# A change to a kernel

A Trainium2 kernel in raw Bass. Each change is traced through the code before it is run; then its result is given, and at the end why.

## The inputs

From the reference program:

~~~python
kernel_name = 'mk_flamingo_gated_d1_seqx_r8_34ac9a'
~~~

The reference program's inputs, by name, type and shape:

~~~text
x: float32 [16, 128, 256]
ctx_2048: float32 [16, 128, 256]
g_xattn: float32 [1]
g_ffn: float32 [1]
L0_xattn_ssm_kernel: float32 [16, 256]
L0_xattn_D: float32 [16]
L0_ffn_w_norm: float32 [256]
L0_ffn_w_router: float32 [256, 32]
L0_ffn_w_gate: float32 [32, 256, 176]
L0_ffn_w_up: float32 [32, 256, 176]
L0_ffn_w_down: float32 [32, 176, 256]
L0_ffn_sw_gate: float32 [256, 704]
L0_ffn_sw_up: float32 [256, 704]
L0_ffn_sw_down: float32 [704, 256]
L0_ffn_w_shared_gate: float32 [256, 1]
~~~

## The kernel

This version passes the check below. Parts that the changes do not touch are left out, as marked.

~~~python
from contextlib import ExitStack
import concourse.bass as bass
from concourse import mybir
F32 = mybir.dt.float32
F32R = mybir.dt.float32r
BF16 = mybir.dt.bfloat16
U32 = mybir.dt.uint32
ALU = mybir.AluOpType
ACT = mybir.ActivationFunctionType
AX = mybir.AxisListType
P = 128
B, S, L = 16, 128, 256
HD = 8
H = S // HD
G, GB = 4, 4
NP_ = H // 2
E, K, F = 32, 4, 176
FC = F // 2
CAP = 128
FS = 704
NF = FS // P
FR = FS - NF * P
NJ = NF + 1
UNITS = NJ + GB
ROW = L + E + 1
NR = E + 1
ACCR = B * S + CAP
KPAD = 384
KVR = 8
HPARTS = 4
NPRE, NW, NX, NO = 5, 16, 8, 8
CLOSE, TAIL = 24, 2
FAR = 1.0e6
LN_EPS, RMS_EPS = 1e-5, 1e-6
UNITS_AT = {(1, 6): [0], (1, 7): [1],
            (2, 0): [2], (2, 1): [3], (2, 2): [4], (2, 3): [5], (2, 4): [6], (2, 5): [7], (2, 6): [8], (2, 7): [9, 10],
            (3, 0): [11], (3, 1): [12], (3, 2): [13], (3, 3): [14], (3, 4): [15, 16], (3, 5): [17], (3, 6): [18], (3, 7): [19, 20]}
UNITS_LATE = range(21, 34)
UNITS_EXPERT = range(34, 40)
def flamingo_block(nc, x, ctx_in, g_xattn, g_ffn, ssm_kernel, ssm_D, w_norm, w_router, w_gate, w_up,
                   w_down, sw_gate, sw_up, sw_down, w_shared_gate, out):
    scratch_k = nc.dram_tensor("taps", [H, KPAD], F32).ap()
    buf = nc.dram_tensor("dispatched", [E * CAP, ROW], F32).ap()
    accs = [nc.dram_tensor(f"expert_sum{i}", [ACCR, L], F32).ap() for i in range(3)]
    with ExitStack() as stack:
        def sb(name, shape, dt=F32):
            return stack.enter_context(nc.sbuf_tensor(name, shape, dt))
        def ps(name, shape):
            return stack.enter_context(nc.psum_tensor(name, shape, F32))
        def sem(name):
            return stack.enter_context(nc.semaphore(name))
        def f32(ap):
            return ap.bitcast(F32)
        def parts(whole, sizes):
            at, got = 0, []
            for n in sizes:
                got.append(whole[:, at:at + n])
                at += n
            return got
        x_sb = sb("x_sb", [P, B, L])
        WGU, WD = 2 * 2 * F, 2 * L
        WSLOT = WGU + WD
        c_sizes = [H * L, 2 * NP_ * 16 * HD, 2 * NP_ * 16 * HD, KVR * 16 * 48, 2 * 16 * HD * HD, 2 * 2 * GB * S, GB * L, GB * L]
        e_sizes = [(NW - NPRE) * WSLOT, NX * ROW, NO * L, 2 * F, 2 * F, 2 * 2 * CAP, 2 * 2 * CAP]
        arena = sb("arena", [P, max(sum(c_sizes), sum(e_sizes))])
        c = parts(arena, c_sizes)
        TT = c[0].rearrange("m (h l) -> m h l", h=H)
# ... lines 68 to 70 left out
        Z = c[4].rearrange("l (a e j i) -> l a e j i", a=2, e=16, j=HD)
# ... lines 72 to 76 left out
        c = parts(arena, e_sizes)
        pre = sb("first_slots", [P, NPRE * WSLOT])
        slots = [pre[:, e * WSLOT:(e + 1) * WSLOT] for e in range(NPRE)]
        slots += [c[0][:, e * WSLOT:(e + 1) * WSLOT] for e in range(NW - NPRE)]
        wgu = [w[:, 0:WGU].rearrange("p (w c f) -> p w c f", w=2, c=2) for w in slots]
        wd = [w[0:FC, WGU:].rearrange("p (c f) -> p c f", c=2) for w in slots]
        xe = c[1].rearrange("p (e r) -> p e r", e=NX)
        ye = c[2].rearrange("p (e l) -> p e l", e=NO)
        sge = c[3].rearrange("p (e f) -> p e f", e=2)
        ae = c[4].rearrange("p (e f) -> p e f", e=2)
        aeT = c[5][0:FC].rearrange("p (e c n) -> p e c n", e=2, c=2)
        xeT = c[6].rearrange("p (e c n) -> p e c n", e=2, c=2)
        s_sizes = [NJ * GB * S, 2 * GB * S, 2 * 2 * GB * S, 2 * 2 * GB * S, 2 * 2 * FS, 2 * 2 * FS]
        with nc.sbuf_tensor("shared", [P, sum(s_sizes)], F32) as shared:
            pass
        LO, HI = 0, 1
        act = sb("act", [P, NJ, GB * S])
        silu_s = sb("silu", [P, 2, GB * S])
        xnT = [sb("xnT_" + n, [P, 2, 2, GB * S], F32R) for n in ("low", "high")]
        swgu = [sb("swgu_" + n, [P, 2, 2 * FS], F32R) for n in ("low", "high")]
        swgu_raw = parts(shared, s_sizes)[4].rearrange("p (c f) -> p c f", c=2)
        sums = [shared[:, i * B * L:(i + 1) * B * L].rearrange("p (i b l) -> p i b l", i=2 * G, b=2) for i in range(3)]
        xnT_f = sb("xnT", [P, 2, GB * S])
        swd = sb("swd", [P, NJ, L])
        wr = sb("wr", [P, 2, NR])
        rows = sb("rows", [P, 2, GB, ROW])
        wsg = sb("wsg", [P, 2])
        wn = sb("wn", [P, 2])
        ident = sb("ident", [P, P])
        tri = sb("tri", [P, P], BF16)
        ones = sb("ones", [P, P], BF16)
        iota_e = sb("iota_e", [P, E])
        slot0 = sb("slot0", [P, E])
        limit = sb("limit", [P, E])
        tok = sb("tok", [P, B])
        d_sb = sb("d_sb", [H, 1])
        gates = sb("gates", [P, 2])
        tg = sb("tg", [P, 2])
        neg_half = sb("neg_half", [P, 2 * GB])
        zrow = sb("zrow", [P, ROW])
        st6 = sb("st6", [P, GB, 6])
        mvq = sb("mvq", [P, GB, 2])
        vq = sb("vq", [P, GB])
        rq = sb("rq", [P, GB])
        nbq = sb("nbq", [P, 2, GB])
        rqs = sb("rqs", [P, 2, GB])
        sx6 = sb("sx6", [P, GB, 6])
        mv = sb("mv", [P, GB, 2])
        vs = sb("vs", [P, 2, GB])
        rs = sb("rs", [P, 2, GB])
        nb1 = sb("nb1", [P, GB])
        ba = sb("ba", [P, GB])
        bb = sb("bb", [P, GB])
        lg = sb("lg", [P, GB, NR])
        mx = sb("mx", [P, GB, 8])
        ix = sb("ix", [P, GB, 8], U32)
        ixf = sb("ixf", [P, GB, 8])
        nmx = sb("nmx", [P, GB])
        ex = sb("ex", [P, GB, E])
        esum = sb("esum", [P, GB])
        ez = sb("ez", [P, GB])
        sgf = sb("sgf", [P, G, GB])
        oh = sb("oh", [P, GB, K, E])
        M = sb("M", [P, GB, E], BF16)
        carry = sb("carry", [P, E])
        rk = sb("rk", [P, GB, E])
        ge = sb("ge", [P, GB, E])
        pk = sb("pk", [P, GB, K, E])
        dst = sb("dst", [P, GB, K])
        dsu = sb("dsu", [P, 2, GB * K], U32)
        ide = sb("ide", [P, NO], U32)
        Y = ps("Y", [P, 4, 512])
        pg = ps("pg", [P, 512])
        pu = ps("pu", [P, 512])
        pd = ps("pd", [P, 512])
        pm = ps("pm", [P, 512])
        first_banks = [pg, pu, pd, pm]
        def k_bank(g, b):
            return first_banks[b] if g == 0 else pd[:, 0:2 * P]
        def q_bank(g, b):
            return Y[:, b] if g == 0 else pd[:, 2 * P:4 * P]
        def late_bank(t, half):
            return pd if t == G - 1 and half else pm
        def down_out(b):
            return (pg, pu)[b % 2][:, 0:L]
        def gu_out(e):
            return Y[:, e % 2, 0:2 * F]
        def xt_out(e):
            return Y[:, 2, 0:2 * CAP]
        def at_out(e):
            return pm[0:FC, 0:2 * CAP]
        def y_out(e):
            return (pd[:], Y[:, 3])[e % 2][:, 0:L]
        names = """ker_in k_zero taps_ready taps_out gate_in wr_in wn_in wr_ready sw_in swd_in w_high w_low
            buf_init acc_init z_ready ident_ready consts out_done tanh_done
            stats_ready rq_ready nbq_ready q_ready k_tr q_tr k_evac q_evac kv_ready conv_done y_used o_ready
            oT_done x1_half x1_ready powed nb_ready coef_ready xn_ready base_ready xn_tr xnT_f xnT_high xnT_low
            lg_done topk_ready ix_done exp_done m_ready rank_done rank_used dst_ready rows_ready
            gate_done up_done silu_done act_ready down_done down_used dve pool
            e_tr e_xT e_gu e_silu e_act e_atr e_aT e_y e_yout fin_add""".split()
        s = {n: sem(n) for n in names}
        x_sem = [sem(f"x_in{g}") for g in range(G)]
        ctx_sem = [sem(f"ctx_in{i}") for i in range(GB)]
        disp_sem = [sem(f"dispatched{t}") for t in range(G)]
        hankel_sem = [sem(f"hankel_in{i}") for i in range(HPARTS)]
        gu_sem = [sem(f"gate_up_weights_in{i}") for i in range(NW)]
        wd_sem = [sem(f"down_weights_in{i}") for i in range(NW)]
        xe_sem = [sem(f"xe_in{i}") for i in range(NX)]
        add_sem = [sem(f"added{i}") for i in range(3)]
        fin_sem = [[sem(f"sum{a}_in{i}") for i in range(2 * G)] for a in range(3)]
        def sum_of(e):
            if e < CLOSE:
                return e % 3
            return e % 2 if e < E - TAIL else 0
        def adds_before(e):
            return 16 * sum(sum_of(i) == sum_of(e) for i in range(e))
        def all_added(a):
            return 16 * sum(sum_of(e) == a for e in range(E))
        def load_x(eng, g):
            eng.dma_start(x_sb[:, GB * g:GB * g + GB, :],
                          x[GB * g:GB * g + GB].rearrange("b s l -> s b l")).then_inc(x_sem[g], 16)
        def load_ctx(eng, t):
            eng.dma_start(ctx_st[:, t % GB, :], ctx_in[t]).then_inc(ctx_sem[t % GB], 16)
        block = stack.enter_context(nc.Block())
        @block.sync
        def _(sp):
# ... lines 203 to 213 left out
            def more_ctx(g):
                for t in range(GB * g, GB * g + GB):
                    sp.wait_ge(s["k_tr"], t - GB + 1)
                    load_ctx(sp, t)
# ... lines 218 to 231 left out
            sp.dma_start(buf.rearrange("(e p) r -> p e r", p=P),
                         zrow[:].rearrange("p (o r) -> p o r", o=1).broadcast_to([P, E, ROW])).then_inc(s["buf_init"], 16)
            more_ctx(2)
            sp.dma_start(swd[:, 0:NF, :], sw_down[0:NF * P, :].rearrange("(j p) l -> p j l", p=P)).then_inc(s["swd_in"], 16)
            sp.dma_start(swd[0:FR, NF, :], sw_down[NF * P:FS, :]).then_inc(s["swd_in"], 16)
            def weights(e):
                w = e % NW
                for j, src in enumerate((w_gate, w_up)):
                    sp.dma_start(wgu[w][:, j], src[e].rearrange("(p c) f -> p c f", c=2)).then_inc(gu_sem[w], 16)
                sp.dma_start(wd[w], w_down[e].rearrange("(p c) f -> p c f", c=2)).then_inc(wd_sem[w], 16)
            for a in accs:
                sp.dma_start(a.rearrange("(n p) l -> p n l", p=P),
                             zrow[:, 0:L].rearrange("p (o r) -> p o r", o=1).broadcast_to([P, ACCR // P, L])).then_inc(s["acc_init"], 16)
            for e in range(NPRE):
                weights(e)
            more_ctx(3)
            sp.wait_ge(s["conv_done"], NP_ * G)
            sp.wait_ge(s["o_ready"], NP_ * G)
            sp.wait_ge(s["oT_done"], 2 * G)
            for e in range(NPRE, NW):
                weights(e)
            def load_xe(e):
                sp.dma_start(xe[:, e % NX, :], buf[e * CAP:(e + 1) * CAP, :]).then_inc(xe_sem[e % NX], 16)
            for t in range(G):
                sp.wait_ge(disp_sem[t], 16 * GB * K)
            for e in range(NX):
                load_xe(e)
            PACE = [e + 3 * e // 4 for e in range(E - NW)]
            for e in range(E):
                for j in range(E - NW):
                    if PACE[j] == e:
                        sp.wait_ge(s["e_y"], e + 1)
                        weights(j + NW)
                if e + NX < E:
                    sp.wait_ge(s["e_yout"], e + 1)
                    load_xe(e + NX)
            def load_sum(a):
                sp.wait_ge(add_sem[a], all_added(a))
                for i in range(2 * G):
                    sp.dma_start(sums[a][:, i], accs[a][i * 2 * P:(i + 1) * 2 * P, :].rearrange("(b p) l -> p b l", p=P)
                                 ).then_inc(fin_sem[a][i], 16)
            sp.wait_ge(s["down_used"], GB * G)
            load_sum(2)
            load_sum(1)
            load_sum(0)
            for i in range(2 * G):
                sp.wait_ge(s["fin_add"], i + 1)
                sp.dma_start(out[2 * i:2 * i + 2].rearrange("b s l -> s b l"), x_sb[:, 2 * i:2 * i + 2, :]).then_inc(s["out_done"], 16)
            sp.wait_ge(s["out_done"], 16 * 2 * G)
        @block.gpsimd
        def _(pool):
            n = [0]
            def link(ins):
                n[0] += 1
                ins.then_inc(s["pool"], 1)
                pool.wait_ge(s["pool"], n[0])
            pool.memset(kp[:, L:KPAD], 0.0).then_inc(s["k_zero"], 1)
            link(pool.memset(ident[:], 0.0))
            pool.affine_select(out=ident[:], in_=ident[:], compare_op=ALU.not_equal, fill=1.0, base=0,
                               pattern=[[-1, P]], channel_multiplier=1).then_inc(s["ident_ready"], 1)
            link(pool.memset(neg_half[:], -0.5))
            last_slot = pool.to_reg(E * CAP - 1)
            last_row = pool.to_reg(ACCR - 1)
            link(pool.memset(zrow[:], 0.0))
            link(pool.iota(ide[:, 0:1], pattern=[[0, 1]], base=B * S, channel_multiplier=1))
            pool.tensor_copy(zrow[:, ROW - 1:ROW], ide[:, 0:1]).then_inc(s["z_ready"], 1)
            def query_pow(g):
                pool.wait_ge(s["stats_ready"], g + 1)
                pool.tensor_tensor(rq[:], vq[:], neg_half[:, 0:GB], ALU.pow).then_inc(s["rq_ready"], 1)
            def products(g, p):
                pool.wait_ge(s["k_evac"], GB * (g + 1))
                if g:
                    pool.wait_ge(s["conv_done"], NP_ * (g - 1) + p + 1)
                k = kT[:, g % 2, p]
                o = kv[:, p % KVR].rearrange("m e (a r t) -> m e a r t", a=3, r=4)
                for blk, (lo, hi) in enumerate(((0, 0), (0, 4), (4, 4))):
                    i0 = k[:, :, lo:lo + 4].rearrange("m e (r t) -> m e r t", t=1).broadcast_to([P, 16, 4, 4])
                    i1 = k[:, :, hi:hi + 4].rearrange("m e (t r) -> m e t r", t=1).broadcast_to([P, 16, 4, 4])
                    ins = pool.tensor_tensor(o[:, :, blk], i0, i1, ALU.mult)
                ins.then_inc(s["kv_ready"], 1)
            def send(t, i):
                if i == 0:
                    pool.wait_ge(s["buf_init"], 16)
                    pool.wait_ge(s["dst_ready"], t + 1)
                    pool.wait_ge(s["rows_ready"], t + 1)
                    pool.wait_ge(s["xn_ready"], t + 1)
                for j in range(2 * i, 2 * i + 2):
                    pool.indirect_dma_start(buf, bass.IndirectOffsetOnAxis(ap=dsu[:, t % 2, j:j + 1], axis=0),
                                            rows[:, t % 2, j // K, :], None, bounds_check=last_slot, oob_is_err=False
                                            ).then_inc(disp_sem[t], 16)
            def token_pow(t):
                pool.wait_ge(s["x1_ready"], t + 1)
                pool.tensor_tensor(rs[:].rearrange("p a b -> p (a b)"), vs[:].rearrange("p a b -> p (a b)"), neg_half[:],
                                   ALU.pow).then_inc(s["powed"], 1)
            def xn_low(t, c):
                pool.wait_ge(s["xnT_high"], 2 * t + c + 1)
                pool.tensor_tensor(xnT[LO][:, t % 2, c], xnT_f[:, c], f32(xnT[HI][:, t % 2, c]), ALU.subtract
                                   ).then_inc(s["xnT_low"], 1)
            query_pow(0)
            products(0, 0)
            products(0, 1)
            link(pool.memset(ones[:], 1.0))
            link(pool.affine_select(out=tri[:], in_=ones[:], compare_op=ALU.is_gt, fill=0.0, base=0,
                                    pattern=[[1, P]], channel_multiplier=-1))
            query_pow(1)
            products(0, 2)
            link(pool.iota(iota_e[:], pattern=[[1, E]], base=0, channel_multiplier=0, allow_small_or_imprecise_dtypes=True))
            link(pool.iota(slot0[:], pattern=[[CAP, E]], base=0, channel_multiplier=0, allow_small_or_imprecise_dtypes=True))
            link(pool.iota(limit[:], pattern=[[CAP, E]], base=CAP, channel_multiplier=0, allow_small_or_imprecise_dtypes=True))
            link(pool.iota(tok[:], pattern=[[S, B]], base=0, channel_multiplier=1, allow_small_or_imprecise_dtypes=True))
            link(pool.tensor_copy(carry[:], slot0[:]))
            pool.sem_inc(s["consts"], 1)
            for p in range(3, NP_):
                products(0, p)
            for c in range(2):
                pool.wait_ge(s["w_high"], c + 1)
                pool.tensor_tensor(swgu[LO][:, c], swgu_raw[:, c], f32(swgu[HI][:, c]), ALU.subtract).then_inc(s["w_low"], 1)
            query_pow(2)
            for p in range(4):
# ... lines 351 to 378 left out
            for e in range(E):
                a = sum_of(e)
                pool.wait_ge(s["e_yout"], e + 1)
                if adds_before(e):
                    pool.wait_ge(add_sem[a], adds_before(e))
                pool.indirect_dma_start(accs[a], bass.IndirectOffsetOnAxis(ap=ide[:, e % NO:e % NO + 1], axis=0),
                                        ye[:, e % NO, :], None, compute_op=ALU.add, bounds_check=last_row
                                        ).then_inc(add_sem[a], 16)
        @block.scalar
        def _(act_e):
# ... lines 389 to 391 left out
            def k_evac(g, b):
                act_e.wait_ge(s["k_tr"] if g == 0 else s["q_tr"], GB * g + b + 1)
                if g >= 2:
                    act_e.wait_ge(s["kv_ready"], NP_ * (g - 1))
                act_e.activation(kT[:, g % 2].rearrange("m p (c b h) i -> m c p b (h i)", c=2, b=GB)[:, :, :, b],
                                 k_bank(g, b)[:, 0:2 * P].rearrange("m (c p r) -> m c p r", c=2, p=NP_), ACT.Copy
                                 ).then_inc(s["k_evac"], 1)
            def q_evac(g, b):
                act_e.wait_ge(s["q_tr"], GB * g + b + 1)
                if g >= 2:
                    act_e.wait_ge(s["y_used"], NP_ * (g - 1))
                act_e.activation(qT[:, g % 2].rearrange("m p (h c b) i -> m c (p h) b i", c=2, b=GB)[:, :, :, b],
                                 q_bank(g, b)[:, 0:2 * P].rearrange("m (c h i) -> m c h i", c=2, i=HD), ACT.Copy
                                 ).then_inc(s["q_evac"], 1)
            def query(g, b):
                act_e.wait_ge(s["nbq_ready"], g)
                act_e.wait_ge(s["q_tr"], GB * (g - 1) + b + 1)
                act_e.activation(q_st[:, b].rearrange("p (c l) -> p c l", c=2)[:, :, ::-1],
                                 x_sb[:, GB * g + b].rearrange("p (c l) -> p c l", c=2), ACT.Identity,
                                 bias=nbq[:, g % 2, b:b + 1], scale=rqs[:, g % 2, b:b + 1]).then_inc(s["q_ready"], 1)
            def silu(n):
                gs, j = n // UNITS, n % UNITS
                if j >= NJ:
                    return
                k = NJ * gs + j
                act_e.wait_ge(s["gate_done"], k + 1)
                if k >= 2:
                    act_e.wait_ge(s["act_ready"], k - 1)
                if j < NF:
                    ins = act_e.activation(silu_s[:, k % 2], pg[:], ACT.Silu)
                else:
                    ins = act_e.activation(silu_s[P - FR:P, k % 2], pg[0:FR, :], ACT.Silu)
                ins.then_inc(s["silu_done"], 1)
            def token_rows(t):
                act_e.wait_ge(s["nb_ready"], t + 1)
                if t >= 2:
                    act_e.wait_ge(disp_sem[t - 2], 16 * GB * K)
                for b in range(GB):
                    ins = act_e.activation(rows[:, t % 2, b, 0:L], x_sb[:, GB * t + b], ACT.Identity,
                                           bias=nb1[:, b:b + 1], scale=rs[:, 1, b:b + 1])
                ins.then_inc(s["xn_ready"], 1)
            def xn_evac(t, c):
                act_e.wait_ge(s["xn_tr"], 2 * t + c + 1)
                if t:
                    act_e.wait_ge(s["lg_done"], t)
                    act_e.wait_ge(s["xnT_low"], 2 * t)
                act_e.activation(xnT_f[:, c], late_bank(t, c)[:], ACT.Copy, scale=wn[:, c:c + 1]).then_inc(s["xnT_f"], 1)
            def xn_high(t, c):
                act_e.wait_ge(s["xnT_f"], 2 * t + c + 1)
                if t >= 2:
                    act_e.wait_ge(s["gate_done"], NJ * (t - 1))
                act_e.activation(xnT[HI][:, t % 2, c], xnT_f[:, c], ACT.Copy).then_inc(s["xnT_high"], 1)
            def exps(t):
                act_e.wait_ge(s["topk_ready"], t + 1)
                for b in range(GB):
                    act_e.activation(ex[:, b, :], lg[:, b, 0:E], ACT.Exp, bias=nmx[:, b:b + 1], accum_out=esum[:, b:b + 1])
                act_e.activation(ez[:], lg[:, :, E], ACT.Exp, scale=-1.0).then_inc(s["exp_done"], 1)
            def base_rows(t):
                act_e.wait_ge(s["coef_ready"], t + 1)
                act_e.wait_ge(s["xn_ready"], t + 1)
                for b in range(GB):
                    xb = x_sb[:, GB * t + b]
                    ins = act_e.activation(xb, xb, ACT.Identity, bias=bb[:, b:b + 1], scale=ba[:, b:b + 1])
                ins.then_inc(s["base_ready"], 1)
# ... lines 456 to 461 left out
            act_e.wait_ge(s["wr_in"], 32)
            act_e.activation(wr[:, :, E], wsg[:], ACT.Copy).then_inc(s["wr_ready"], 1)
            act_e.wait_ge(s["wn_in"], 16)
            for b in range(GB):
# ... lines 466 to 470 left out
            for c in range(2):
                act_e.activation(swgu[HI][:, c], swgu_raw[:, c], ACT.Copy).then_inc(s["w_high"], 1)
            for g in range(1, G):
                t = g - 1
# ... lines 475 to 486 left out
                        xn_evac(t, 1)
                        for c in range(2):
                            xn_high(t, c)
                    if p == 4:
                        exps(t)
                    if p == 5:
                        base_rows(t)
            t = G - 1
            late = iter(UNITS_LATE)
            silu(next(late))
            silu(next(late))
            token_rows(t)
            silu(next(late))
            xn_evac(t, 0)
            xn_evac(t, 1)
            for c in range(2):
                xn_high(t, c)
            silu(next(late))
            silu(next(late))
            exps(t)
            base_rows(t)
            for n in late:
                silu(n)
            def e_xT(e):
                act_e.wait_ge(s["e_tr"], e + 1)
                if e >= 2:
                    act_e.wait_ge(s["e_gu"], e - 1)
                for c in range(2):
                    ins = act_e.activation(xeT[:, e % 2, c, :], xt_out(e)[:, c * P:(c + 1) * P], ACT.Copy, scale=wn[:, c:c + 1])
                ins.then_inc(s["e_xT"], 1)
            def e_silu(e):
                act_e.wait_ge(s["e_gu"], e + 1)
                if e >= 2:
                    act_e.wait_ge(s["e_act"], e - 1)
                act_e.activation(sge[:, e % 2, :], gu_out(e)[:, 0:F], ACT.Silu).then_inc(s["e_silu"], 1)
            e_xT(0)
            e_xT(1)
            for e in range(E):
                e_silu(e)
                if e + 2 < E:
                    e_xT(e + 2)
                if 1 <= e <= len(UNITS_EXPERT):
                    silu(UNITS_EXPERT[e - 1])
        @block.vector
        def _(dve):
            n = [0]
            def mark(ins):
                n[0] += 1
                ins.then_inc(s["dve"], 1)
                return n[0]
            def after(k):
                dve.wait_ge(s["dve"], k)
            def link(ins):
                after(mark(ins))
            def x_tile(g, b):
                return x_sb[:, GB * g + b]
            dve.wait_ge(s["ker_in"], 32)
            link(dve.tensor_copy(kp[:, 0:L], k_raw[:, ::-1]))
            dve.wait_ge(s["k_zero"], 1)
            dve.tensor_tensor(kp[:, L - 1:L], kp[:, L - 1:L], d_sb[:], ALU.add).then_inc(s["taps_ready"], 1)
            def q_stats(g):
                dve.wait_ge(x_sem[g], 16)
                for b in range(GB):
                    ins = dve.bn_stats(st6[:, b, :], x_tile(g, b))
                link(ins)
                for b in range(GB):
                    ins = dve.bn_aggr(mvq[:, b, :], st6[:, b, :])
                link(ins)
                if g:
                    dve.wait_ge(s["rq_ready"], g)
                dve.tensor_scalar(vq[:], mvq[:, :, 1], LN_EPS, None, ALU.add).then_inc(s["stats_ready"], 1)
            def q_coef(g):
                dve.wait_ge(s["rq_ready"], g + 1)
                if g >= 3:
                    dve.wait_ge(s["q_ready"], GB * (g - 1))
                dve.tensor_copy(rqs[:, g % 2], rq[:])
                dve.scalar_tensor_tensor(out=nbq[:, g % 2], in0=mvq[:, :, 0], scalar=-1.0, in1=rq[:], op0=ALU.mult, op1=ALU.mult
                                         ).then_inc(s["nbq_ready"], 1)
            q_stats(0)
            dve.wait_ge(s["rq_ready"], 1)
            for b in range(GB):
                dve.tensor_scalar(q_st[:, b].rearrange("p (c l) -> p c l", c=2)[:, :, ::-1],
                                  x_tile(0, b).rearrange("p (c l) -> p c l", c=2), mvq[:, b, 0:1], rq[:, b:b + 1],
                                  ALU.subtract, ALU.mult).then_inc(s["q_ready"], 1)
            q_stats(1)
            def mult(g, p):
                k = NP_ * g + p
                dve.wait_ge(s["conv_done"], k + 1)
# ... lines 575 to 582 left out
                z = Z[:, p % 2]
                dve.tensor_tensor(z[:, :, 0:4, 0:4], y[:, :, 0], qs[0].broadcast_to([P, 16, 4, 4]), ALU.mult)
                dve.tensor_tensor(z[:, :, 4:8, 0:4], y[:, :, 1].rearrange("l e r t -> l e t r"),
                                  qs[0].broadcast_to([P, 16, 4, 4]), ALU.mult)
                dve.tensor_tensor(z[:, :, :, 4:8], y[:, :, 1:3].rearrange("l e a r t -> l e (a r) t"),
                                  qs[1].broadcast_to([P, 16, 8, 4]), ALU.mult).then_inc(s["y_used"], 1)
            def reduce(g, p):
                k = NP_ * g + p
                dve.wait_ge(s["y_used"], k + 1)
                if g >= 2:
                    dve.wait_ge(s["oT_done"], 2 * (g - 1))
                dve.tensor_reduce(oT[:, g % 2, :, 2 * HD * p:2 * HD * (p + 1)].rearrange("l e (a j) -> l a e j", a=2),
                                  Z[:, p % 2].rearrange("l (a e) j t -> l a e j t", a=2), AX.X, ALU.add).then_inc(s["o_ready"], 1)
            def use(n):
                gs, j = n // UNITS, n % UNITS
                k = NJ * gs + j
                if j < NJ:
                    dve.wait_ge(s["silu_done"], k + 1)
                    if j < NF:
                        dve.wait_ge(s["up_done"], NF * gs + j + 1)
                        ins = dve.tensor_tensor(act[:, j, :], silu_s[:, k % 2], pu[:], ALU.mult)
                    else:
                        ins = dve.tensor_tensor(act[0:FR, j, :], silu_s[P - FR:P, k % 2], pg[P - FR:P, :], ALU.mult)
                    ins.then_inc(s["act_ready"], 1)
                else:
# ... lines 608 to 610 left out
                    dve.scalar_tensor_tensor(out=x_tile(gs, b), in0=down_out(b), scalar=sgf[:, gs, b:b + 1], in1=x_tile(gs, b),
                                             op0=ALU.mult, op1=ALU.add).then_inc(s["down_used"], 1)
            x1_mark, sgf_mark = {}, {}
            def x1(t, half):
                dve.wait_ge(s["oT_done"], 2 * t + half + 1)
                if t == 0 and half == 0:
                    dve.wait_ge(s["tanh_done"], 1)
                o = late_bank(t, half)[:].rearrange("p (b c l) -> p b c l", b=2, c=2)
                for i in range(2):
                    xt = x_tile(t, 2 * half + i).rearrange("p (c l) -> p c l", c=2)
                    ins = dve.scalar_tensor_tensor(out=xt, in0=o[:, i, :, ::-1], scalar=tg[:, 0:1], in1=xt,
                                                   op0=ALU.mult, op1=ALU.add)
                ins.then_inc(s["x1_half"], 1)
            def token_stats(t):
                dve.wait_ge(s["x1_half"], 2 * t + 2)
                for b in range(GB):
                    ins = dve.bn_stats(sx6[:, b, :], x_tile(t, b))
                x1_mark[t] = mark(ins)
            def token_vars(t):
                after(x1_mark[t])
                if t:
                    dve.wait_ge(s["coef_ready"], t)
                for b in range(GB):
                    ins = dve.bn_aggr(mv[:, b, :], sx6[:, b, :])
                link(ins)
                if t:
                    dve.wait_ge(s["powed"], t)
                dve.tensor_scalar(vs[:, 1], mv[:, :, 1], 1.0 + RMS_EPS, RMS_EPS * LN_EPS, ALU.mult, ALU.add)
                dve.tensor_scalar(vs[:, 0], mv[:, :, 1], LN_EPS, None, ALU.add).then_inc(s["x1_ready"], 1)
            def token_shift(t):
                dve.wait_ge(s["powed"], t + 1)
                if t:
                    dve.wait_ge(s["xn_ready"], t)
                dve.scalar_tensor_tensor(out=nb1[:], in0=mv[:, :, 0], scalar=-1.0, in1=rs[:, 1], op0=ALU.mult, op1=ALU.mult
                                         ).then_inc(s["nb_ready"], 1)
            def token_coef(t):
                if t:
                    dve.wait_ge(s["base_ready"], t)
                link(dve.tensor_scalar(ba[:], rs[:, 0], tg[:, 1:2], None, ALU.mult))
                link(dve.scalar_tensor_tensor(out=bb[:], in0=mv[:, :, 0], scalar=-1.0, in1=ba[:], op0=ALU.mult, op1=ALU.mult))
                dve.tensor_scalar(ba[:], ba[:], 1.0, None, ALU.add).then_inc(s["coef_ready"], 1)
            def top(t):
                dve.wait_ge(s["lg_done"], t + 1)
                if t:
                    dve.wait_ge(s["exp_done"], t)
                link(dve.tensor_copy(lg[:], pm[:, 0:GB * NR].rearrange("p (b n) -> p b n", b=GB)))
                for b in range(GB):
                    ins = dve.max(mx[:, b, :], lg[:, b, 0:E])
                link(ins)
                dve.tensor_scalar(nmx[:], mx[:, :, 0], -1.0, None, ALU.mult).then_inc(s["topk_ready"], 1)
            def top_masks(t):
                for b in range(GB):
                    ins = dve.max_index(ix[:, b, :], mx[:, b, :], lg[:, b, 0:E])
                ins.then_inc(s["ix_done"], 1)
                dve.wait_ge(s["ix_done"], t + 1)
                link(dve.tensor_copy(ixf[:], ix[:]))
                link(dve.tensor_tensor(oh[:], iota_e[:].rearrange("p (a b e) -> p a b e", a=1, b=1).broadcast_to([P, GB, K, E]),
                                       ixf[:, :, 0:K].rearrange("p b (k e) -> p b k e", e=1).broadcast_to([P, GB, K, E]),
                                       ALU.is_equal))
                if t:
                    dve.wait_ge(s["rank_done"], t)
                with nc.allow_low_precision(reason="sums of zeros and at most one 1"):
                    dve.tensor_reduce(M[:], oh[:].rearrange("p b k e -> p b e k"), AX.X, ALU.add).then_inc(s["m_ready"], 1)
            def token_gates(t):
                dve.wait_ge(s["exp_done"], t + 1)
                if t >= 2:
                    dve.wait_ge(disp_sem[t - 2], 16 * GB * K)
                k = mark(dve.reciprocal(esum[:], esum[:]))
                dve.tensor_copy(rows[:, t % 2, :, L + E], tok[:, GB * t:GB * t + GB])
                j = mark(dve.tensor_scalar(ez[:], ez[:], 1.0, None, ALU.add))
                after(k)
                k = mark(dve.tensor_scalar(esum[:], esum[:], tg[:, 1:2], None, ALU.mult))
                after(j)
                j = mark(dve.reciprocal(ez[:], ez[:]))
                after(k)
                dve.tensor_tensor(rows[:, t % 2, :, L:L + E], ex[:],
                                  esum[:].rearrange("p (b e) -> p b e", e=1).broadcast_to([P, GB, E]), ALU.mult
                                  ).then_inc(s["rows_ready"], 1)
                after(j)
                sgf_mark[t] = mark(dve.tensor_scalar(sgf[:, t], ez[:], tg[:, 1:2], None, ALU.mult))
            def token_slots(t):
                dve.wait_ge(s["rank_done"], t + 1)
                first = carry[:].rearrange("p (b e) -> p b e", b=1).broadcast_to([P, GB, E])
                link(dve.tensor_tensor(rk[:], pm[:, 0:GB * E].rearrange("p (b e) -> p b e", b=GB), first, ALU.add))
                link(dve.tensor_tensor(ge[:], rk[:], limit[:].rearrange("p (b e) -> p b e", b=1).broadcast_to([P, GB, E]), ALU.is_ge))
                dve.tensor_tensor(carry[:], carry[:], pm[:, GB * E:(GB + 1) * E], ALU.add).then_inc(s["rank_used"], 1)
                link(dve.scalar_tensor_tensor(out=rk[:], in0=ge[:], scalar=FAR, in1=rk[:], op0=ALU.mult, op1=ALU.add))
                link(dve.tensor_tensor(pk[:], oh[:], rk[:].rearrange("p b (k e) -> p b k e", k=1).broadcast_to([P, GB, K, E]), ALU.mult))
                link(dve.tensor_reduce(dst[:], pk[:], AX.X, ALU.add))
                if t >= 2:
                    dve.wait_ge(disp_sem[t - 2], 16 * GB * K)
                dve.tensor_copy(dsu[:, t % 2], dst[:].rearrange("p b k -> p (b k)")).then_inc(s["dst_ready"], 1)
            for p in range(NP_):
                mult(0, p)
                if p == 1:
                    q_coef(1)
                if p == 6:
                    q_stats(2)
                reduce(0, p)
            q_coef(2)
            dve.wait_ge(s["consts"], 1)
            waiting = []
            for g in range(1, G):
                t = g - 1
                for p in range(NP_):
                    mult(g, p)
                    if p == 0:
                        x1(t, 0)
                    if p == 1:
                        token_stats(t)
                    if p == 2:
                        token_shift(t)
                    if p == 4:
                        top(t)
                    if p == 5:
# ... lines 726 to 759 left out
            use(next(late))
            top(t)
            top_masks(t)
            use(next(late))
            use(next(late))
            token_slots(t)
            token_gates(t)
            for k in late:
                use(k)
            def e_act(e):
                dve.wait_ge(s["e_silu"], e + 1)
                if e >= 2:
                    dve.wait_ge(s["e_atr"], e - 1)
                dve.tensor_tensor(ae[:, e % 2, :], sge[:, e % 2, :], gu_out(e)[:, F:2 * F], ALU.mult).then_inc(s["e_act"], 1)
            def e_aT(e):
                dve.wait_ge(s["e_atr"], e + 1)
                if e >= 2:
                    dve.wait_ge(s["e_y"], e - 1)
                dve.tensor_copy(aeT[:, e % 2], at_out(e).rearrange("f (c n) -> f c n", c=2)).then_inc(s["e_aT"], 1)
            def e_yout(e):
                if e >= NO:
                    dve.wait_ge(add_sem[sum_of(e - NO)], adds_before(e - NO) + 16)
                dve.wait_ge(s["e_y"], e + 1)
                dve.tensor_copy(ide[:, e % NO:e % NO + 1], xe[:, e % NX, ROW - 1:ROW])
                dve.tensor_scalar(ye[:, e % NO, :], y_out(e), xe[:, e % NX, L + e:L + e + 1], None, ALU.mult
                                  ).then_inc(s["e_yout"], 1)
            e_act(0)
            e_act(1)
            e_aT(0)
            for e in range(E):
                if e + 2 < E:
                    e_act(e + 2)
                if e + 1 < E:
                    e_aT(e + 1)
                e_yout(e)
                if e < len(UNITS_EXPERT):
                    use(UNITS_EXPERT[e])
            def add_sum(a, i):
                dve.wait_ge(fin_sem[a][i], 16)
                xs = x_sb[:, 2 * i:2 * i + 2, :]
                return dve.tensor_tensor(xs, xs, sums[a][:, i], ALU.add)
            for a in (2, 1):
                for i in range(2 * G):
                    ins = add_sum(a, i)
                link(ins)
            for i in range(2 * G):
                add_sum(0, i).then_inc(s["fin_add"], 1)
        @block.tensor
        def _(pe):
            def k_tr(g, b):
                pe.wait_ge(ctx_sem[b], 16 * (g + 1))
                if g:
                    pe.wait_ge(s["q_evac"], GB * g + b)
                for c in range(2):
                    ins = pe.transpose(k_bank(g, b)[:, c * P:(c + 1) * P], ctx_st[:, b, c * P:(c + 1) * P], ident[:])
                ins.then_inc(s["k_tr"], 1)
            def q_tr(g, b):
                pe.wait_ge(s["q_ready"], GB * g + b + 1)
                for c in range(2):
                    ins = pe.transpose(q_bank(g, b)[:, c * P:(c + 1) * P], q_st[:, b, c * P:(c + 1) * P], ident[:])
                ins.then_inc(s["q_tr"], 1)
# ... lines 821 to 837 left out
            PARTS = ((HI, HI), (HI, LO), (LO, HI))
            def split_product(out_, gs, col):
                n = len(PARTS) * 2
                for k in range(n):
                    c = k // len(PARTS)
                    a, b = PARTS[k % len(PARTS)]
                    ins = pe.matmul(out_, swgu[a][:, c, col:col + P], xnT[b][:, gs % 2, c, :], start=(k == 0), stop=(k == n - 1))
                return ins
# ... lines 846 to 859 left out
            def down(gs, b):
                if b == 0:
                    pe.wait_ge(s["swd_in"], 32)
                    pe.wait_ge(s["act_ready"], NJ * gs + NJ)
                if b >= 2:
                    pe.wait_ge(s["down_used"], GB * gs + b - 1)
                for j in range(NJ):
                    w = min(P, FS - j * P)
                    ins = pe.matmul(down_out(b), act[0:w, j, b * S:(b + 1) * S], swd[0:w, j, :], start=(j == 0), stop=(j == NJ - 1))
                ins.then_inc(s["down_done"], 1)
            def unit(n):
                gs, j = n // UNITS, n % UNITS
                if j < NJ:
                    gate_up(gs, j)
                else:
                    down(gs, j - NJ)
            def out_tr(t, half):
                pe.wait_ge(s["o_ready"], NP_ * t + NP_)
                if half and late_bank(t, half) is pm:
                    pe.wait_ge(s["x1_half"], 2 * t + 1)
                if t and half == 0:
                    pe.wait_ge(s["rank_used"], t)
                for i in range(2):
                    for c in range(2):
                        ins = pe.transpose(late_bank(t, half)[:, (2 * i + c) * P:(2 * i + c + 1) * P],
                                           oT[:, t % 2, c * GB + 2 * half + i, :], ident[:])
                ins.then_inc(s["oT_done"], 1)
            def xn_transposes(t, c):
                pe.wait_ge(s["xn_ready"], t + 1)
                if c and late_bank(t, c) is pm:
                    pe.wait_ge(s["xnT_f"], 2 * t + 1)
                for b in range(GB):
                    ins = pe.transpose(late_bank(t, c)[:, b * S:(b + 1) * S], rows[:, t % 2, b, c:L:2], ident[:])
                ins.then_inc(s["xn_tr"], 1)
            def logits(t):
                pe.wait_ge(s["wr_ready"], 1)
                pe.wait_ge(s["xnT_f"], 2 * t + 2)
                for b in range(GB):
                    for c in range(2):
                        ins = pe.matmul(pm[:, b * NR:(b + 1) * NR], xnT_f[:, c, b * S:(b + 1) * S], wr[:, c, :],
                                        start=(c == 0), stop=(c == 1))
                ins.then_inc(s["lg_done"], 1)
            def rank(t):
                pe.wait_ge(s["consts"], 1)
                pe.wait_ge(s["m_ready"], t + 1)
                for b in range(GB):
                    o = pm[:, b * E:(b + 1) * E]
                    pe.matmul(o, tri[:], M[:, b, :], start=True, stop=(b == 0))
                    for a in range(b):
                        pe.matmul(o, ones[:], M[:, a, :], start=False, stop=(a == b - 1))
                for a in range(GB):
                    ins = pe.matmul(pm[:, GB * E:(GB + 1) * E], ones[:], M[:, a, :], start=(a == 0), stop=(a == GB - 1))
                ins.then_inc(s["rank_done"], 1)
# ... lines 913 to 942 left out
                        rank(t)
            t = G - 1
            late = iter(UNITS_LATE)
            out_tr(t, 0)
            out_tr(t, 1)
            unit(next(late))
            unit(next(late))
            unit(next(late))
            xn_transposes(t, 0)
            xn_transposes(t, 1)
            logits(t)
            unit(next(late))
            unit(next(late))
            rank(t)
            for n in late:
                unit(n)
            def x_tr(e):
                pe.wait_ge(xe_sem[e % NX], 16 * (e // NX) + 16)
                if e == 0:
                    pe.wait_ge(s["y_used"], NP_ * G)
                if e:
                    pe.wait_ge(s["e_xT"], e)
                for c in range(2):
                    ins = pe.transpose(xt_out(e)[:, c * P:(c + 1) * P], xe[:, e % NX, c:L:2], ident[:])
                ins.then_inc(s["e_tr"], 1)
            def gate_up_e(e):
                pe.wait_ge(gu_sem[e % NW], 32 * (e // NW) + 32)
                pe.wait_ge(s["e_xT"], e + 1)
                if e >= 2:
                    pe.wait_ge(s["e_act"], e - 1)
                for c in range(2):
                    ins = pe.matmul(gu_out(e), xeT[:, e % 2, c, :], wgu[e % NW][:, :, c, :], start=(c == 0), stop=(c == 1))
                ins.then_inc(s["e_gu"], 1)
            def a_tr(e):
                pe.wait_ge(s["e_act"], e + 1)
                if e == 0:
                    pe.wait_ge(s["rank_used"], G)
                else:
                    pe.wait_ge(s["e_aT"], e)
                for c in range(2):
                    ins = pe.transpose(at_out(e)[:, c * CAP:(c + 1) * CAP], ae[:, e % 2, c:F:2], ident[:])
                ins.then_inc(s["e_atr"], 1)
            def down_e(e):
                pe.wait_ge(wd_sem[e % NW], 16 * (e // NW) + 16)
                pe.wait_ge(s["e_aT"], e + 1)
                if e >= 2:
                    pe.wait_ge(s["e_yout"], e - 1)
                for c in range(2):
                    ins = pe.matmul(y_out(e), aeT[:, e % 2, c, :], wd[e % NW][:, c, :], start=(c == 0), stop=(c == 1))
                ins.then_inc(s["e_y"], 1)
            x_tr(0)
            x_tr(1)
            gate_up_e(0)
            x_tr(2)
            gate_up_e(1)
            a_tr(0)
            for e in range(E):
                if e + 3 < E:
# ... lines 1001 to 1005 left out
                down_e(e)
                if e < len(UNITS_EXPERT):
                    unit(UNITS_EXPERT[e])
_INS = ['x', 'ctx_2048', 'g_xattn', 'g_ffn', 'L0_xattn_ssm_kernel', 'L0_xattn_D', 'L0_ffn_w_norm', 'L0_ffn_w_router',
        'L0_ffn_w_gate', 'L0_ffn_w_up', 'L0_ffn_w_down', 'L0_ffn_sw_gate', 'L0_ffn_sw_up', 'L0_ffn_sw_down',
        'L0_ffn_w_shared_gate']
def kernel(**inputs):
# ... lines 1013 to 1018 left out
    for name in _INS:
        a = _np.ascontiguousarray(inputs[name])
        arrays[f"in_{name}_dram"] = a
        args.append(nc.dram_tensor(f"in_{name}_dram", a.shape, _mybir.dt.from_np(a.dtype), kind="ExternalInput").ap())
    args.append(nc.dram_tensor("out_0_dram", (B, S, L), F32, kind="ExternalOutput").ap())
# ... lines 1024 to 1027 left out
~~~

## The check

Each version is built for the chip and then run in the instruction-level simulator with its race detector on. The run must end, and the outputs must be finite and agree with the reference within bounds. A version can fail by a data race, a semaphore race, a deadlock, NaN or inf, wrong values, a read of memory that it has not written, or a refusal by the build. The simulator fills memory that was never written with NaN and refuses most reads of bytes that still belong to an earlier tile.

## Change 1, to the kernel above

~~~diff
--- before.py
+++ after.py
@@ -28,7 +28,7 @@
 KPAD = 384
 KVR = 8
 HPARTS = 4
-NPRE, NW, NX, NO = 5, 16, 8, 8
+NPRE, NW, NX, NO = 2, 13, 8, 8
 CLOSE, TAIL = 24, 2
 FAR = 1.0e6
 LN_EPS, RMS_EPS = 1e-5, 1e-6
@@ -100,6 +100,8 @@
         swd = sb("swd", [P, NJ, L])
         wr = sb("wr", [P, 2, NR])
         rows = sb("rows", [P, 2, GB, ROW])
+        we = [sb("we_" + n, [P, 2, 2, 2 * F], F32R) for n in ("low", "high")]
+        xs = [sb("xe_" + n, [P, 2, 2, CAP], F32R) for n in ("low", "high")]
         wsg = sb("wsg", [P, 2])
         wn = sb("wn", [P, 2])
         ident = sb("ident", [P, P])
@@ -141,7 +143,6 @@
         carry = sb("carry", [P, E])
         rk = sb("rk", [P, GB, E])
         ge = sb("ge", [P, GB, E])
-        pk = sb("pk", [P, GB, K, E])
         dst = sb("dst", [P, GB, K])
         dsu = sb("dsu", [P, 2, GB * K], U32)
         ide = sb("ide", [P, NO], U32)
@@ -173,7 +174,7 @@
             oT_done x1_half x1_ready powed nb_ready coef_ready xn_ready base_ready xn_tr xnT_f xnT_high xnT_low
             lg_done topk_ready ix_done exp_done m_ready rank_done rank_used dst_ready rows_ready
             gate_done up_done silu_done act_ready down_done down_used dve pool
-            e_tr e_xT e_gu e_silu e_act e_atr e_aT e_y e_yout fin_add""".split()
+            e_tr e_xT e_x_high e_x_low e_w_high e_w_low e_gu e_silu e_act e_atr e_aT e_y e_yout fin_add""".split()
         s = {n: sem(n) for n in names}
         x_sem = [sem(f"x_in{g}") for g in range(G)]
         ctx_sem = [sem(f"ctx_in{i}") for i in range(GB)]
@@ -261,6 +262,7 @@
                 for j in range(E - NW):
                     if PACE[j] == e:
                         sp.wait_ge(s["e_y"], e + 1)
+                        sp.wait_ge(s["e_w_low"], e + 1)
                         weights(j + NW)
                 if e + NX < E:
                     sp.wait_ge(s["e_yout"], e + 1)
@@ -510,21 +512,36 @@
             def e_xT(e):
                 act_e.wait_ge(s["e_tr"], e + 1)
                 if e >= 2:
-                    act_e.wait_ge(s["e_gu"], e - 1)
+                    act_e.wait_ge(s["e_x_low"], e - 1)
                 for c in range(2):
                     ins = act_e.activation(xeT[:, e % 2, c, :], xt_out(e)[:, c * P:(c + 1) * P], ACT.Copy, scale=wn[:, c:c + 1])
                 ins.then_inc(s["e_xT"], 1)
+            def e_x_high(e):
+                act_e.wait_ge(s["e_xT"], e + 1)
+                if e >= 2:
+                    act_e.wait_ge(s["e_gu"], e - 1)
+                act_e.activation(xs[HI][:, e % 2], xeT[:, e % 2], ACT.Copy).then_inc(s["e_x_high"], 1)
+            def e_w_high(e):
+                act_e.wait_ge(gu_sem[e % NW], 32 * (e // NW) + 32)
+                if e >= 2:
+                    act_e.wait_ge(s["e_gu"], e - 1)
+                act_e.activation(we[HI][:, e % 2], wgu[e % NW].rearrange("p w c f -> p c w f"), ACT.Copy).then_inc(s["e_w_high"], 1)
             def e_silu(e):
                 act_e.wait_ge(s["e_gu"], e + 1)
                 if e >= 2:
                     act_e.wait_ge(s["e_act"], e - 1)
                 act_e.activation(sge[:, e % 2, :], gu_out(e)[:, 0:F], ACT.Silu).then_inc(s["e_silu"], 1)
-            e_xT(0)
-            e_xT(1)
+            e_w_high(0)
+            e_w_high(1)
+            for e in range(2):
+                e_xT(e)
+                e_x_high(e)
             for e in range(E):
                 e_silu(e)
                 if e + 2 < E:
                     e_xT(e + 2)
+                    e_x_high(e + 2)
+                    e_w_high(e + 2)
                 if 1 <= e <= len(UNITS_EXPERT):
                     silu(UNITS_EXPERT[e - 1])
         @block.vector
@@ -695,8 +712,8 @@
                 link(dve.tensor_tensor(ge[:], rk[:], limit[:].rearrange("p (b e) -> p b e", b=1).broadcast_to([P, GB, E]), ALU.is_ge))
                 dve.tensor_tensor(carry[:], carry[:], pm[:, GB * E:(GB + 1) * E], ALU.add).then_inc(s["rank_used"], 1)
                 link(dve.scalar_tensor_tensor(out=rk[:], in0=ge[:], scalar=FAR, in1=rk[:], op0=ALU.mult, op1=ALU.add))
-                link(dve.tensor_tensor(pk[:], oh[:], rk[:].rearrange("p b (k e) -> p b k e", k=1).broadcast_to([P, GB, K, E]), ALU.mult))
-                link(dve.tensor_reduce(dst[:], pk[:], AX.X, ALU.add))
+                link(dve.tensor_tensor(oh[:], oh[:], rk[:].rearrange("p b (k e) -> p b k e", k=1).broadcast_to([P, GB, K, E]), ALU.mult))
+                link(dve.tensor_reduce(dst[:], oh[:], AX.X, ALU.add))
                 if t >= 2:
                     dve.wait_ge(disp_sem[t - 2], 16 * GB * K)
                 dve.tensor_copy(dsu[:, t % 2], dst[:].rearrange("p b k -> p (b k)")).then_inc(s["dst_ready"], 1)
@@ -783,12 +800,28 @@
                 dve.tensor_copy(ide[:, e % NO:e % NO + 1], xe[:, e % NX, ROW - 1:ROW])
                 dve.tensor_scalar(ye[:, e % NO, :], y_out(e), xe[:, e % NX, L + e:L + e + 1], None, ALU.mult
                                   ).then_inc(s["e_yout"], 1)
+            def e_w_low(e):
+                dve.wait_ge(s["e_w_high"], e + 1)
+                dve.tensor_tensor(we[LO][:, e % 2].rearrange("p c (w f) -> p c w f", w=2), wgu[e % NW].rearrange("p w c f -> p c w f"),
+                                  f32(we[HI][:, e % 2]).rearrange("p c (w f) -> p c w f", w=2), ALU.subtract).then_inc(s["e_w_low"], 1)
+            def e_x_low(e):
+                dve.wait_ge(s["e_x_high"], e + 1)
+                dve.tensor_tensor(xs[LO][:, e % 2], xeT[:, e % 2], f32(xs[HI][:, e % 2]), ALU.subtract).then_inc(s["e_x_low"], 1)
+            for e in range(2):
+                e_w_low(e)
+                e_x_low(e)
             e_act(0)
+            e_x_low(2)
+            e_w_low(2)
             e_act(1)
             e_aT(0)
             for e in range(E):
+                if e + 3 < E:
+                    e_x_low(e + 3)
                 if e + 2 < E:
                     e_act(e + 2)
+                if e + 3 < E:
+                    e_w_low(e + 3)
                 if e + 1 < E:
                     e_aT(e + 1)
                 e_yout(e)
@@ -966,12 +999,15 @@
                     ins = pe.transpose(xt_out(e)[:, c * P:(c + 1) * P], xe[:, e % NX, c:L:2], ident[:])
                 ins.then_inc(s["e_tr"], 1)
             def gate_up_e(e):
-                pe.wait_ge(gu_sem[e % NW], 32 * (e // NW) + 32)
-                pe.wait_ge(s["e_xT"], e + 1)
+                pe.wait_ge(s["e_w_low"], e + 1)
+                pe.wait_ge(s["e_x_low"], e + 1)
                 if e >= 2:
                     pe.wait_ge(s["e_act"], e - 1)
-                for c in range(2):
-                    ins = pe.matmul(gu_out(e), xeT[:, e % 2, c, :], wgu[e % NW][:, :, c, :], start=(c == 0), stop=(c == 1))
+                n = len(PARTS) * 2
+                for k in range(n):
+                    a, b = PARTS[k // 2]
+                    c = k % 2
+                    ins = pe.matmul(gu_out(e), xs[a][:, e % 2, c, :], we[b][:, e % 2, c, :], start=(k == 0), stop=(k == n - 1))
                 ins.then_inc(s["e_gu"], 1)
             def a_tr(e):
                 pe.wait_ge(s["e_act"], e + 1)
~~~

### Trace

1. The diff, hunk by hunk.
 - `NPRE, NW` go from 5, 16 to 2, 13. This touches `pre`, `slots`, `gu_sem`, `wd_sem`, `PACE` and `range(E - NW)`.
 - New SBUF tensors `we` and `xs`, low and high, F32R.
 - `pk` is removed.
 - New semaphores `e_x_high`, `e_x_low`, `e_w_high`, `e_w_low`.
 - Sync: an added `e_w_low` wait before a slot reload.
 - Scalar: `e_xT` waits on `e_x_low`; new `e_x_high`, `e_w_high`, and new loop order.
 - Vector: `token_slots` multiplies into `oh` in place; new `e_w_low`, `e_x_low`, called up to `e + 3`.
 - Tensor: `gate_up_e` waits on the low halves and runs six matmuls into `gu_out(e)`.

2. Space. `we` adds 2·1408 = 2816 words, `xs` adds 2·512 = 1024, together 3840. `pre` loses 3·1216 = 3648 and `pk` loses 512, together 4160. The arena still has 11 slots, so `e_sizes` sums to 19464 against `c_sizes` 20480 and its size stays 20480. The total falls by 320 words, and the passing version fitted. Semaphores: four more names, six fewer slot semaphores.

3. `oh` in place. Does anyone still need the one-hot values? `M` is reduced from `oh` in `top_masks(t)`; `token_slots` waits `rank_done` at t + 1, and `rank` waits `m_ready`, so that reduce has finished. The product is elementwise over the same pattern, linked, then reduced into `dst`, linked. The next write of `oh` is `top_masks(t + 1)` (where it sits in the middle groups is left out), and printed lines show it rebuilt whole from `iota_e` and `ixf`. This closes.

4. `xs` and `xeT` reuse. `e_xT(e)` overwrites `xeT[:, e % 2]` after `e_x_low` reaches e - 1, that is after `e_x_low(e-2)`, which itself follows `e_x_high(e-2)`. `e_x_high(e)` waits `e_gu` at e - 1, so `gate_up_e(e-2)` has finished reading `xs[HI]`; that matmul had waited for `e_x_low(e-2)`, the other reader. `e_x_low(e)` follows `e_x_high(e)`, so `xs[LO]` is free too. Ordered.

5. `we` reuse. `e_w_high(e)` waits `gu_sem[e % NW]` at 32·(e // 13) + 32 (two DMAs of 16 each per trip) and `e_gu` at e - 1. By the same chain `we[HI]` and `we[LO]` are free. For e = 13: slot 0, wait 64, met only after both reload DMAs.

6. Slot overwrite. `weights(13)` goes to slot 0 at e = 0 after `e_y` >= 1 and `e_w_low` >= 1. The readers of slot 0 are `e_w_high(0)`, `e_w_low(0)` and `down_e(0)`. The first two are covered by `e_w_low`, the third by `e_y`. No race.

7. Operands. `gu_out(e)` is 352 fp32 columns, inside one 512-column bank. `start` is on k = 0 only, and the six products are high·high, high·low, low·high, each for both c. `e_w_high` writes `we[HI][:, e % 2]`, shape [P, 2, 352], from an input viewed as [P, 2, 2, 176]: equal element counts in the same c, w, f order, but a different rank. The Vector form rearranges to match and this one does not. Whether the builder insists on equal shapes for an activation is not shown, and the Trainium skill does not say. It stays a risk of refusal, not a finding.

8. Start of the expert pipeline. `e_x_low(2)` needs `e_x_high(2)`, which needs `e_gu` >= 1 and `x_tr(2)`; Tensor issues `gate_up_e(0)`, then `x_tr(2)`. `gate_up_e(0)` needs only the low halves of expert 0, made before `e_act(0)`. `e_act(0)` needs `e_silu(0)`, the first item in the Scalar loop. No cycle. At Vector trip 0, `e_x_low(3)` needs Scalar trip 1, whose `e_silu(1)` needs `gate_up_e(1)`, already possible. The order of the other Tensor calls inside the loop is partly left out; the next steps use only the printed waits.

9. Reload pacing. `PACE = [e + 3 * e // 4 for e in range(E - NW)]` now has 19 entries, not 16. Values: j = 0 gives 0, j = 1 gives 1, j = 2 gives 3, j = 14 gives 14 + 10 = 24, j = 15 gives 15 + 11 = 26, j = 16 gives 28, j = 17 gives 29, j = 18 gives 31. Each j loads expert j + 13 once `e_y` reaches `PACE[j] + 1`. In the passing version the last was j = 15: expert 31 at `e_y` >= 27.

10. Question: can expert 31's load ever start? j = 18 requires `e_y` >= 32. `e_y` reaches 32 only by `down_e(31)`, which waits `wd_sem[31 % 13 = 5]` at 16·2 + 16 = 48. The third 16 on slot 5 comes from `weights(31)` itself. Loads into slot 5 are experts 5, 18, 31, so only 32 is available beforehand. The load waits for its own consumer: a cycle from printed lines alone.

11. Does the queue stop sooner? Vector trip e runs `e_w_low(e + 3)` before `e_aT(e + 1)`. `down_e(e + 1)` waits `e_aT` >= e + 2, so before `e_w_low(e + 3)` finishes `e_y` is at most e + 1. `e_w_low(m)` thus needs `PACE[m - 13] + 1 <= m - 2`.
 - m = 16: `PACE[3]` = 5, needs 6, available 14.
 - m = 27: `PACE[14]` = 24, needs 25, available 25. It just passes.
 - m = 28: `PACE[15]` = 26, needs 27, available 26. It fails.

12. The cycle at m = 28 written out. Vector trip 25 stands at `dve.wait_ge(s["e_w_high"], 29)`. Scalar's `e_w_high(28)`, in trip 26, waits `gu_sem[2]` at 32·2 + 32 = 96; experts 2 and 15 gave 64. Sync at e = 26 stands at `sp.wait_ge(s["e_y"], 27)`. `down_e(26)` waits `e_aT` >= 27, and `e_aT(26)` comes after `e_w_low(28)` on Vector. The four engines wait in a ring. No other writer of these semaphores exists, and timing cannot change it.

13. The added wait `e_w_low` >= e + 1 adds nothing worse: at e = 26 it asks for 27, and 28 increments already exist by then.

14. Weighing. Reuse of `we`, `xs`, `xeT`, `oh` and the slots is ordered, and space shrinks. The certain fault is the pacing table: kept at slope 7/4 while the lead shrank from 16 slots to 13. It stops every schedule at expert 28. The rank mismatch in `e_w_high` could only matter if the builder rejects it. The forecast is a deadlock.

Verdict before the run: it deadlocks (chance of passing: 2 in 100).

### Result

The version deadlocked.

~~~text
DeadlockException: Deadlock detected!
simulate(): machine quiescent with 5 timeline(s) still parked — deadlock:
  Core 0: PE waits for DVE, DVE waits for ACT, ACT waits for SP, SP waits for PE.
  Core 0: PE is stuck at I-4291 (EventSemaphore, just before kernel.py:1010): e_w_low (Sem165) is 28 and must be >= 29. DVE I-2569 (TensorTensor, kernel.py:805) would add 1, but comes 2 instructions after I-2566, where DVE is stuck; 3 more instructions would add to it.
  Core 0: DVE is stuck at I-2566 (EventSemaphore, just before kernel.py:790): e_silu (Sem167) is 27 and must be >= 28. ACT I-1426 (Activation, kernel.py:533) would add 1, but comes 3 instructions after I-1422, where ACT is stuck; 4 more instructions would add to it.
  Core 0: ACT is stuck at I-1422 (EventSemaphore, just before kernel.py:528): gate_up_weights_in2 (Sem192) is 64 and must be >= 96. SP I-283 (DMACopy, kernel.py:241) would add 16, but comes 1 instruction after I-282, where SP is stuck; 1 more instruction would add to it.
  Core 0: SP is stuck at I-282 (EventSemaphore, just before kernel.py:241): e_y (Sem171) is 26 and must be >= 27. PE I-4306 (Matmult, kernel.py:1027) would add 1, but comes 12 instructions after I-4291, where PE is stuck; 5 more instructions would add to it.
  Core 0: PL is stuck at I-722 (EventSemaphore, just before kernel.py:386): e_yout (Sem172) is 25 and must be >= 26. DVE I-2576 (TensorScalarPtr, kernel.py:801) would add 1, but comes 7 instructions after I-2566, where DVE is stuck; 6 more instructions would add to it.
~~~

## Trying a fix

Steps 11 and 12 found this fault: `gate_up_weights_in2` is 64 of 96 while SP holds expert 28's load for `e_y` 27, now 26. Only DVE's place differs: `e_act(27)`, waiting for `e_silu` 28. Repair needs `PACE[j] <= j + 10`; halving the extra slope supplies it for all 19 entries.

~~~diff
--- before.py
+++ after.py
@@ -258,5 +258,5 @@
             for e in range(NX):
                 load_xe(e)
-            PACE = [e + 3 * e // 4 for e in range(E - NW)]
+            PACE = [e + e // 2 for e in range(E - NW)]
             for e in range(E):
                 for j in range(E - NW):
~~~

The largest entry becomes `PACE[18]` = 27, so expert 31 loads at `e_y` 28, below the 29 that can be reached before `e_w_high(31)`. Every entry stays at least j, so `e_y` and `e_w_low` still cover the old slot's readers. Space and semaphore counts do not change. The remaining risk is numerical error or a race in the last experts, which the deadlock would have hidden; the printed waits suggest neither. Chance of passing: 91 in 100.

The patched version passed the check.

The run confirms that all experts are loaded and that the values and races pass; the patched version was not run on a chip. The patch cures the fault, adds no wait and keeps the whole change. It gives up the steeper spacing of reloads. "Only DVE's place differs" is false: PE stands in `gate_up_e(28)`, whereas step 12 names only `down_e(26)` as PE's place in the ring. That `e_y` can reach 29 before expert 31's load is needed rests partly on PE's loop order, whose lines are left out. "halving the extra slope" is false: 3/4 becomes 1/2, a cut of one third.

## Why change 1 failed

A reload's trigger must be a count that its consumers can reach without that reload. This follows from the semaphore counts and in-order queues. Before the change, 16 slots allowed `PACE[j] <= j + 13`, and the largest excess over j was 11. That older bound takes `gate_up_e(e + 2)` to come before `down_e(e)` on PE; the lines are left out and untouched by the diff, and the message shows this order for expert 28. The Trainium skill, "Debugging Trainium Hangs", lists unsatisfiable waits as a cause of hangs, so a chip would hang too.

The trace in hindsight. The forecast was right, by the right cause; steps 11 and 12 decided it. One detail in step 12 is false: "Vector trip 25 stands at `dve.wait_ge(s["e_w_high"], 29)`". It stands one call earlier, in `e_act(27)`, because `e_silu(27)` follows `e_w_high(28)` on Scalar. The ring has the same four engines. The build accepted the version, which settles step 7's doubt about the differing ranks in `e_w_high`. Step 10's later cycle at expert 31 is correct arithmetic but was never reached; the patched version has neither cycle. Step 8 left part of PE's order open; the message shows `gate_up_e(28)` before `down_e(26)`, so PE waits there for `e_w_low`, and not yet for `e_aT` in `down_e(26)` as step 12's ring has it.

To carry over. When a weight ring loses slots or a new stage reads its slots further ahead, recompute each reload trigger for the last experts against the highest consumer count reachable before that load is needed.
